# A change to a kernel

A Trainium2 kernel in raw Bass. Each change is traced through the code before it is run; then its result is given, and at the end why.

## The inputs

From the reference program:

~~~python
kernel_name = 'mk_xattn_ffn_d1_seqx_r4_a8d2b6'
~~~

The reference program's inputs, by name, type and shape:

~~~text
x: float32 [16, 256, 256]
ctx_1024: float32 [16, 77, 256]
L0_xattn_w_q: float32 [256, 256]
L0_xattn_b_q: float32 [256]
L0_xattn_w_k: float32 [256, 256]
L0_xattn_b_k: float32 [256]
L0_xattn_w_v: float32 [256, 256]
L0_xattn_b_v: float32 [256]
L0_xattn_w_o: float32 [256, 256]
L0_xattn_b_o: float32 [256]
L0_ffn_router_w: float32 [256, 8]
L0_ffn_gate_w: float32 [8, 256, 1024]
L0_ffn_up_w: float32 [8, 256, 1024]
L0_ffn_down_w: float32 [8, 1024, 256]
~~~

## The kernel

This version passes the check below. Parts that the changes do not touch are left out, as marked.

~~~python
from contextlib import ExitStack
import numpy as np
import concourse.bass as bass
from concourse import mybir
from concourse.alu_op_type import AluOpType as ALU
F32 = mybir.dt.float32
F16 = mybir.dt.float16
I32 = mybir.dt.int32
U32 = mybir.dt.uint32
ACT = mybir.ActivationFunctionType
AX = mybir.AxisListType
P = 128
B, S, D = 16, 256, 256
KS = 77
H, DK = 16, 16
E, F = 8, 1024
T = B * S
KC = D // P
NT = S // P
FC = F // P
HG = 4
UNITS = NT * H // HG
VW = DK + 1
EPS = 1e-5
WS = 32.0
S_SCALE = 1.0 / (WS * WS * 4.0)
H_DOWN = 1.0 / 256.0
TS = 256
PAD = 2 * TS
REGION = T + PAD
RW = D + E + 1
WCOLS = 3 * KC * F
PIECE = 512
PIECES = WCOLS // PIECE
STEPS = FC // 2
RSQRT_SEED = 0x5F3759DF
LN_STEPS = 1 + 3 + 9 + 1
LOW_ON_ACT = (1, 2, 3, 4, 5, 6)
ROUTE = 3
STAGES = 6
SCATTER = 2 * NT * 16
LOW = -3.0e38
class At:
    def __init__(self, plus, reg=None, times=0):
        self.plus, self.reg, self.times = plus, reg, times
    def __add__(self, n):
        return At(self.plus + n, self.reg, self.times)
    def __sub__(self, n):
        return self + (-n)
    def value(self, per, k=0):
        n = per * self.plus + k
        return n if self.reg is None else self.reg * (per * self.times) + n
def after(eng, sem, value):
    if not isinstance(value, int) or value > 0:
        eng.wait_ge(sem, value)
def apart(eng, passed):
    eng.sem_inc(passed, 1)
def build(nc, x, ctx_t, w_q, b_q, w_k, b_k, w_v, b_v, w_o, b_o, router_w, gate_w, up_w, down_w, out):
    rows_dram = nc.dram_tensor("expert_rows", (E * REGION, RW), F32, kind="Internal").ap()
    x_tiles = x.rearrange("(b t p) d -> b p t d", t=NT, p=P)
    out_tiles = out[0:T, :].rearrange("(b t p) d -> b p t d", t=NT, p=P)
    with ExitStack() as stack:
        def sb(name, shape, dt=F32):
            return stack.enter_context(nc.sbuf_tensor(name, shape, dt))
        def bank(name):
            return stack.enter_context(nc.psum_tensor(name, [P, 512], F32))
        def sem(name):
            return stack.enter_context(nc.semaphore(name))
        ident = sb("ident", [P, P])
        ident16 = sb("ident16", [P, P], F16)
        before = sb("before", [P, P], F16)
# ... lines 72 to 91 left out
        bo = sb("bo", [P, D])
        xin = sb("xin", [P, NT, D])
        xn = sb("xn", [P, NT, D])
        ln_stats = sb("ln_stats", [P, 2 * NT, 6])
# ... lines 96 to 111 left out
        v_parts = sb("v_parts", [KS, 2, 2, H, VW], F16)
        row_max = sb("row_max", [P, 2, HG])
        probs = sb("probs", [P, 2, HG, KS])
        pt_hi = sb("pt_hi", [KS, 2, HG * P], F16)
        pt_lo = sb("pt_lo", [KS, 2, HG * P], F16)
        inv_sum = sb("inv_sum", [P, H])
        att = sb("att", [P, NT, D])
        at_hi = sb("at_hi", [P, KC, S], F16)
        at_lo = sb("at_lo", [P, KC, S], F16)
        xres = sb("xres", [P, NT, D])
        x2 = sb("x2", [P, NT, D])
        x2n = sb("x2n", [P, NT, D])
        x2t = sb("x2t", [P, KC, 2, S], F16)
        rows = sb("rows", [P, 2, NT, RW])
        expl = sb("expl", [P, NT, E])
# ... lines 127 to 162 left out
        banks = [bank(f"bank{n}") for n in range(8)]
        ps_score = [banks[0], banks[1]]
        ps_probs = [banks[2], banks[3]]
        ps_att, ps_a, ps_r, ps_c = banks[4:8]
# ... lines 167 to 182 left out
        const_ready = sem("const_ready")
        x_in = sem("x_in")
        xres_in = sem("xres_in")
        cx_in = sem("cx_in")
# ... lines 187 to 201 left out
        s_made = sem("s_made")
        max_ready = sem("max_ready")
        shifted = sem("shifted")
        exp_ready = sem("exp_ready")
# ... lines 206 to 217 left out
        xb_ready = sem("xb_ready")
        x2_ready = sem("x2_ready")
        x_summed = sem("x_summed")
        x2_summed = sem("x2_summed")
        ln = sem("ln")
        x2n_ready = sem("x2n_ready")
# ... lines 224 to 231 left out
        shift_ready = sem("shift_ready")
        expl_ready = sem("expl_ready")
        both_ready = sem("both_ready")
        ranks_made = sem("ranks_made")
        cw_ready = sem("cw_ready")
        slots_ready = sem("slots_ready")
        row_hi_ready = sem("row_hi_ready")
        row_ready = sem("row_ready")
# ... lines 240 to 262 left out
        def load_expert(eng, e):
            for m, w in enumerate((gate_w, up_w)):
                eng.dma_start(e_stage[:, m * KC * F:(m + 1) * KC * F].rearrange("p (c f) -> p c f", c=KC),
                              w[bass.ds(e, 1), :, :].rearrange("a (c p) f -> p (a c) f", p=P)).then_inc(e_in, 16)
            eng.dma_start(e_stage[:, 2 * KC * F:].rearrange("p (c d) -> p c d", c=FC),
                          down_w[bass.ds(e, 1), :, :].rearrange("a (c p) d -> p (a c) d", p=P)).then_inc(e_in, 16)
        def batches(eng, body):
            for first in range(STAGES):
                body(*[At(first - stage) if first >= stage else None for stage in range(STAGES)])
            with eng.Fori(0, (B - STAGES) // 2) as k:
                for odd in range(2):
                    body(*[At(STAGES + odd - stage, k, 2) for stage in range(STAGES)])
            for first in range(B, B + STAGES - 1):
                body(*[At(first - stage) if first - stage < B else None for stage in range(STAGES)])
        def unit(c, b, a, u):
            at, v = (c, u + UNITS) if u < 0 else (b, u) if u < UNITS else (a, u - UNITS)
            return (at, v) if at else None
        def low_done(eng, i, u):
            back, v = divmod(u, UNITS)
            on_act = v in LOW_ON_ACT
            done = [w for w in range(v + 1) if (w in LOW_ON_ACT) == on_act]
            per = len(LOW_ON_ACT) if on_act else UNITS - len(LOW_ON_ACT)
            after(eng, lo_by_act if on_act else lo_by_dve, i.value(per, per * back + len(done)))
        def of_act(u):
            return len([w for w in LOW_ON_ACT if w <= u])
        def experts(eng, body):
            with eng.Fori(0, E // 2) as pair:
                for parity in range(2):
                    e = pair * 2 + parity
                    n = eng.value_load(tiles_i[0:1, bass.ds(e, 1)], min_val=2, max_val=T // TS)
                    first = eng.value_load(base_i[0:1, bass.ds(e, 1)], min_val=0, max_val=2 * T // TS + E)
                    body(e, parity, first, n)
        @block.sync
        def _(sp):
            for n, w in enumerate((w_q, w_k, w_v, w_o)):
                sp.dma_start(w_stage[:, n, :, :], w.rearrange("(c p) e -> p c e", p=P)).then_inc(w_in, 16)
            sp.dma_start(xin[:], x_tiles[0]).then_inc(x_in, 16)
            sp.dma_start(cx[:], ctx_t[0].rearrange("(c p) k -> p c k", p=P)).then_inc(cx_in, 16)
            sp.dma_start(bq[:], b_q).then_inc(r_in, 16)
# ... lines 302 to 307 left out
            def load_a(j):
                after(sp, xn_ready, j.value(NT))
                sp.dma_start(xin[:], x_tiles[bass.ds(j.value(1), 1)].rearrange("a p t d -> p (a t) d")).then_inc(x_in, 16)
                after(sp, cx_lo_ready, j.value(1))
                sp.dma_start(cx[:], ctx_t[bass.ds(j.value(1), 1)].rearrange("a (c p) k -> p (a c) k", p=P)).then_inc(cx_in, 16)
            def store_c(j):
                after(sp, x2_ready, j.value(1, 1))
                sp.dma_start(out_tiles[bass.ds(j.value(1), 1)].rearrange("a p t d -> p (a t) d"), x2[:]).then_inc(x2_out, 16)
            def load_c(j):
                after(sp, x2_ready, j.value(1))
                sp.dma_start(xres[:], x_tiles[bass.ds(j.value(1), 1)].rearrange("a p t d -> p (a t) d")).then_inc(xres_in, 16)
            load_a(At(1))
# ... lines 320 to 328 left out
            def pad_expert(e):
                at = sp.value_load(pad_i[0:1, bass.ds(e, 1)], min_val=0, max_val=E * REGION - PAD)
                for half in range(PAD // TS):
                    sp.dma_start(rows_dram[bass.ds(at + half * TS, TS), :].rearrange("(s p) w -> p s w", p=P),
                                 pads[:]).then_inc(pad_out, 16)
# ... lines 334 to 337 left out
            def tiles(e, parity, first, n):
                sp.wait_ge(pad_out, e * (16 * PAD // TS) + 16 * PAD // TS)
                apart(sp, passed)
                with sp.Fori(0, n) as j:
                    sp.wait_ge(raw_free, first + j + 1)
                    sp.dma_start(raw[:], rows_dram[bass.ds(e * REGION + j * TS, TS), :].rearrange(
                        "(s p) w -> p s w", p=P)).then_inc(raw_in, 16)
                pad_expert((e + 1) % E)
# ... lines 346 to 356 left out
        def _(pe):
            def three(dst, a_hi, a_lo, b_hi, b_lo, chunks):
                for c in range(chunks):
                    pe.matmul(dst, a_hi(c), b_hi(c), start=c == 0, stop=False)
                    pe.matmul(dst, a_hi(c), b_lo(c), start=False, stop=False)
                    mm = pe.matmul(dst, a_lo(c), b_hi(c), start=False, stop=c == chunks - 1)
                return mm
            def turn_x(j):
                after(pe, xn_ready, j.value(NT, NT))
                after(pe, kv_full, j.value(KC + 1, KC + 1))
                for t in range(NT):
                    for c in range(KC):
                        mm = pe.transpose(ps_a[:, c * S + t * P:c * S + (t + 1) * P], xn[:, t, c * P:(c + 1) * P], ident[:])
                mm.then_inc(xt_turned, 1)
            def project_kv(j):
                after(pe, cx_lo_ready, j.value(1, 1))
                after(pe, q_lo_ready, j.value(KC))
                for m in range(KC):
                    three(ps_a[:, m * KS:(m + 1) * KS],
                          lambda c: w_hi[:, 1, c, m * P:(m + 1) * P], lambda c: w_lo[:, 1, c, m * P:(m + 1) * P],
                          lambda c: cx_hi[:, c, :], lambda c: cx_lo[:, c, :], KC)
                three(ps_a[0:KS, KC * KS:KC * KS + D], lambda c: cx_hi[:, c, :], lambda c: cx_lo[:, c, :],
                      lambda c: w_hi[:, 2, c, :], lambda c: w_lo[:, 2, c, :], KC).then_inc(kv_made, 1)
            def project_q(j):
                after(pe, xt_lo_ready, j.value(1, 1))
                for m in range(KC):
                    mm = three(ps_a[:, m * S:(m + 1) * S],
                               lambda c: w_hi[:, 0, c, m * P:(m + 1) * P], lambda c: w_lo[:, 0, c, m * P:(m + 1) * P],
                               lambda c: xt_hi[:, c, :], lambda c: xt_lo[:, c, :], KC)
                mm.then_inc(q_made, 1)
            def score(i, par, u):
                t, v = divmod(u, UNITS // NT)
                m, half = divmod(v, 2)
                if u == 0:
                    after(pe, q_lo_ready, i.value(KC, KC))
                    after(pe, kd_hi_ready, i.value(1, 1))
                    after(pe, kd_lo_ready, i.value(1, 1))
                after(pe, shifted, i.value(UNITS, u - 1))
                keys = [k_diag[:, par, l, m, half * HG:(half + 1) * HG, :].rearrange("p h k -> p (h k)") for l in range(2)]
                three(ps_score[u % 2][:, 0:HG * KS],
                      lambda c: q_hi[:, par, m, t * P:(t + 1) * P], lambda c: q_lo[:, par, m, t * P:(t + 1) * P],
                      lambda c: keys[0], lambda c: keys[1], 1).then_inc(s_made, 1)
            def turn_probs(i, u):
                after(pe, exp_ready, i.value(UNITS, u + 1))
                low_done(pe, i, u - 2)
                for h in range(HG):
                    mm = pe.matmul(ps_probs[u % 2][0:KS, h * P:(h + 1) * P], probs[:, u % 2, h, :], ident[:], is_transpose=True,
                                   start=h == 0, stop=h == HG - 1)
                mm.then_inc(p_turned, 1)
            def take_high(i, u):
                after(pe, pt_hi_ready, i.value(UNITS, u + 1))
                pe.matmul(ps_probs[u % 2][0:KS, :], minus16[0:KS, 0:KS], pt_hi[:, u % 2, :],
                          start=False, stop=True, skip_group_check=True).then_inc(p_rest, 1)
            def weigh_values(i, par, u):
# ... lines 411 to 415 left out
                low_done(pe, i, u)
                for g in range(HG):
                    h = v * HG + g
                    mm = three(ps_att[:, h * VW:(h + 1) * VW],
                               lambda c: pt_hi[:, u % 2, g * P:(g + 1) * P], lambda c: pt_lo[:, u % 2, g * P:(g + 1) * P],
                               lambda c: v_parts[:, par, 0, h, :], lambda c: v_parts[:, par, 1, h, :], 1)
                mm.then_inc(pv_made, 1)
            def turn_att(j):
                after(pe, att_ready, j.value(NT, NT))
                after(pe, x2_ready, j.value(1))
                for t in range(NT):
                    for c in range(KC):
                        mm = pe.transpose(ps_c[:, c * S + t * P:c * S + (t + 1) * P], att[:, t, c * P:(c + 1) * P], ident[:])
                mm.then_inc(at_turned, 1)
            def project_o(j):
                after(pe, at_lo_ready, j.value(1, 1))
                for t in range(NT):
                    mm = three(ps_c[:, t * D:(t + 1) * D],
                               lambda c: at_hi[:, c, t * P:(t + 1) * P], lambda c: at_lo[:, c, t * P:(t + 1) * P],
                               lambda c: w_hi[:, 3, c, :], lambda c: w_lo[:, 3, c, :], KC)
                mm.then_inc(o_made, 1)
            def turn_x2(r, par):
                after(pe, row_ready, r.value(2, 2))
                after(pe, slots_ready, r.value(1))
                parts = rows[:, par, :, 0:D].bitcast(F16)
                for c in range(KC):
                    for l in range(2):
                        for t in range(NT):
                            mm = pe.transpose(ps_x2t[:, c, l, t * P:(t + 1) * P],
                                              parts[:, t, l * D + c * P:l * D + (c + 1) * P], ident16[:])
                mm.then_inc(x2_turned, 1)
            def router(r):
                after(pe, x2t_ready, r.value(1, 1))
                for t in range(NT):
                    mm = three(ps_logits[:, t, :],
                               lambda c: x2t[:, c, 0, t * P:(t + 1) * P], lambda c: x2t[:, c, 1, t * P:(t + 1) * P],
                               lambda c: r_hi[:, c, :], lambda c: r_lo[:, c, :], KC)
                mm.then_inc(logits_made, 1)
            def ranks(r):
                after(pe, both_ready, r.value(1, 1))
                pe.matmul(ps_ranks[0], before[:], both16[:, 0, :], start=True, stop=True)
                pe.matmul(ps_ranks[1], before[:], both16[:, 1, :], start=True, stop=False)
                pe.matmul(ps_ranks[1], ones16[:], both16[:, 0, :], start=False, stop=True)
                pe.matmul(ps_ranks[2], ones16[:], both16[:, 0, :], start=True, stop=False)
                pe.matmul(ps_ranks[2], ones16[:], both16[:, 1, :], start=False, stop=True).then_inc(ranks_made, 1)
            pe.wait_ge(const_ready, 10)
            pe.wait_ge(w_lo_ready, 5)
            def body(n, a, b, c, r, z):
                extra = {0: [(z, ranks)],
                         1: [(a, turn_x), (c, turn_att)],
                         3: [(a, project_q), (c, project_o)],
                         4: [(r, lambda r: turn_x2(r, r.plus % 2))],
                         5: [(r, router)],
                         7: [(n, project_kv)]}
                for u in range(UNITS):
                    if at := unit(c, b, a, u + 2):
                        score(at[0], at[0].plus % 2, at[1])
                    if (at := unit(c, b, a, u - 1)) and at[1] in LOW_ON_ACT:
                        take_high(*at)
                    if at := unit(c, b, a, u - 2):
                        weigh_values(at[0], at[0].plus % 2, at[1])
                    if b:
                        turn_probs(b, u)
                    for at, stage in extra.get(u, []):
                        if at:
                            stage(at)
            batches(pe, body)
            def turn_rows(g):
                pe.wait_ge(raw_in, g * 16 + 16)
                parts = raw[:, :, 0:D].bitcast(F16)
                for c in range(KC):
                    for s in range(2):
                        for l in range(2):
                            mm = pe.transpose(ps_xt[c][:, l, s * P:(s + 1) * P],
                                              parts[:, s, l * D + c * P:l * D + (c + 1) * P], ident16[:])
                mm.then_inc(xg_turned, 1)
            def gate_up(g, parity, s):
                if s == 0:
                    pe.wait_ge(xg_act, g + 1)
                    pe.wait_ge(xg_vec, g + 1)
                if s >= 2:
                    pe.wait_ge(h_ready, g * STEPS + (s - 1))
                for k in range(2):
                    f = 2 * s + k
                    for m, dst in ((0, ps_gate[s % 2]), (1, ps_up[s % 2])):
                        at = lambda c: m * KC * F + c * F + f * P
                        mm = three(dst[:, k * TS:(k + 1) * TS],
                                   lambda c: e_hi[:, parity, at(c):at(c) + P], lambda c: e_lo[:, parity, at(c):at(c) + P],
                                   lambda c: xg[:, c, 0, :], lambda c: xg[:, c, 1, :], KC)
                mm.then_inc(gu_made, 1)
            def down(g, parity, s):
                pe.wait_ge(h_lo_ready, g * STEPS + (s + 1))
                if s == 0:
                    pe.wait_ge(y_ready, g * 2 + 1)
# ... lines 510 to 523 left out
            def tile(g, parity, parity_after):
                gate_up(g, parity, 1)
                down(g, parity, 0)
                gate_up(g, parity, 2)
                down(g, parity, 1)
                turn_rows(g + 1)
                gate_up(g, parity, 3)
                down(g, parity, 2)
                gate_up(g + 1, parity_after, 0)
                down(g, parity, 3)
            def tiles(e, parity, first, n):
                rest = pe.value_load(rest_i[0:1, bass.ds(e, 1)], min_val=1, max_val=T // TS - 1)
                last = pe.value_load(last_i[0:1, bass.ds(e, 1)], min_val=1, max_val=2 * T // TS + 2 * E)
                with pe.Fori(0, rest) as j:
                    tile(pe.snap(first + j), parity, parity)
                pe.wait_ge(e_lo_ready, e * PIECES + 2 * PIECES)
                tile(last, parity, 1 - parity)
            experts(pe, tiles)
        @block.scalar
        def _(act):
# ... lines 544 to 549 left out
            def split_x(j):
                after(act, xt_turned, j.value(1, 1))
                after(act, q_made, j.value(1))
                act.activation(xt_hi[:].rearrange("p c s -> p (c s)"), ps_a[:], ACT.Copy).then_inc(xt_hi_ready, 1)
            def split_q(j, par):
                after(act, q_made, j.value(1, 1))
                after(act, s_made, j.value(UNITS, -UNITS))
                for m in range(KC):
                    act.activation(q_hi[:, par, m, :], ps_a[:, m * S:(m + 1) * S], ACT.Identity,
                                   bias=bq32[:, m:m + 1]).then_inc(q_hi_ready, 1)
            def exponentials(i, u):
                after(act, shifted, i.value(UNITS, u + 1))
                act.activation(probs[:, u % 2, :, :], probs[:, u % 2, :, :], ACT.Exp, scale=S_SCALE).then_inc(exp_ready, 1)
            def split_probs(i, u):
                after(act, p_turned, i.value(UNITS, u + 1))
                after(act, pv_made, i.value(UNITS, u - 1))
                act.activation(pt_hi[:, u % 2, :], ps_probs[u % 2][0:KS, :], ACT.Copy).then_inc(pt_hi_ready, 1)
            def split_att(j):
                after(act, at_turned, j.value(1, 1))
                after(act, o_made, j.value(1))
                act.activation(at_hi[:].rearrange("p c s -> p (c s)"), ps_c[:], ACT.Copy).then_inc(at_hi_ready, 1)
            def copy_x2(r):
                after(act, x2_turned, r.value(1, 1))
                act.activation(x2t[:].rearrange("p c l s -> p (c l s)"), ps_x2t[:].rearrange("p c l s -> p (c l s)"),
                               ACT.Copy).then_inc(x2t_ready, 1)
            def router_exp(r):
                after(act, shift_ready, r.value(1, 1))
                act.activation(expl[:], expl[:], ACT.Exp, scale=1.0 / WS).then_inc(expl_ready, 1)
            def low_probs(i, u):
                after(act, p_rest, i.value(len(LOW_ON_ACT), of_act(u)))
                act.activation(pt_lo[:, u % 2, :], ps_probs[u % 2][0:KS, :], ACT.Copy).then_inc(lo_by_act, 1)
            def norm(j, which, src, dst, used, per, ready, m):
                after(act, ln, m.value(LN_STEPS, LN_STEPS))
                after(act, used, j.value(per))
                for t in range(NT):
                    at = which * NT + t
                    act.activation(dst[:, t, :], src[:, t, :], ACT.Identity, bias=ln_bias[:, at:at + 1],
                                   scale=ln_rstd[:, at:at + 1]).then_inc(ready, 1)
            def body(n, a, b, c, r, z):
                m = a or (r and r + 3)
                extra = {0: [(a, lambda j: norm(j, 0, xin, xn, xt_turned, 1, xn_ready, m))],
                         1: [(a, split_x), (c, split_att)],
                         2: [(r, lambda j: norm(j, 1, x2, x2n, row_ready, 2, x2n_ready, m))],
                         4: [(a, lambda j: split_q(j, j.plus % 2)), (r, copy_x2)],
                         7: [(r, router_exp)]}
                for u in range(UNITS):
                    if b:
                        split_probs(b, u)
                    if (at := unit(c, b, a, u - 1)) and at[1] in LOW_ON_ACT:
                        low_probs(*at)
                    if at := unit(c, b, a, u + 1):
                        exponentials(*at)
                    for at, stage in extra.get(u, []):
                        if at:
                            stage(at)
            batches(act, body)
            def split_weights(e, parity, n):
                cols = slice(n * PIECE, (n + 1) * PIECE)
                act.activation(e_hi[:, parity, cols], e_stage[:, cols], ACT.Copy, scale=WS).then_inc(e_hi_ready, 1)
            act.wait_ge(e_in, 48)
            for n in range(PIECES):
                split_weights(0, 0, n)
            act.wait_ge(e_lo_ready, PIECES)
            load_expert(act, 1)
            act.wait_ge(xg_turned, 1)
            act.activation(xg[:, 0, :, :], ps_xt[0], ACT.Copy).then_inc(xg_act, 1)
            def silu_step(g, s):
                act.wait_ge(gu_made, g * STEPS + (s + 1))
                if s == STEPS - 1:
                    act.wait_ge(xg_turned, g + 2)
                    act.activation(xg[:, 0, :, :], ps_xt[0], ACT.Copy).then_inc(xg_act, 1)
                act.activation(g_act[:, s % 2, :], ps_gate[s % 2][:], ACT.Silu, scale=1.0 / WS).then_inc(silu_ready, 1)
                act.wait_ge(h_ready, g * STEPS + (s + 1))
                act.activation(h_hi[:, 2 * s:2 * s + 2, :].rearrange("p f t -> p (f t)"), h_full[:, s % 2, :],
                               ACT.Copy).then_inc(h_hi_ready, 1)
            def tile(g, e, parity, prepare):
                for n, s in enumerate((1, 2, 3, 0)):
                    silu_step(g if s else g + 1, s)
                    if prepare:
                        if n == 0:
                            act.wait_ge(e_in, e * 48 + 96)
                        for piece in range(3 * n, 3 * n + 3):
                            split_weights(e + 1, 1 - parity, piece)
            silu_step(0, 0)
            def tiles(e, parity, first, n):
                tile(first, e, parity, True)
                act.wait_ge(e_lo_ready, e * PIECES + 2 * PIECES)
                load_expert(act, (e + 2) % E)
                with act.Fori(1, n) as j:
                    tile(act.snap(first + j), e, parity, False)
# ... lines 640 to 642 left out
        def _(dve):
            def twos(ap):
                return ap.unsqueeze(2)
            for n in range(4):
                dve.wait_ge(w_hi_ready, n + 1)
# ... lines 648 to 653 left out
            for full, scaled in ((bq, bq32), (bk, bk32), (bv, bv32)):
                dve.tensor_scalar(scaled[:], full[:], WS, None, ALU.mult).then_inc(bias_ready, 1)
            dve.memset(ln_mv[:], 0.0).then_inc(bias_ready, 1)
            dve.wait_ge(const_ready, 10)
            dve.tensor_copy(expert_f[:], expert_i[:]).then_inc(bias_ready, 1)
            dve.tensor_copy(next_row[:], region_i[:]).then_inc(bias_ready, 1)
            dve.wait_ge(bias_ready, 6)
            def sum_x(j, which, src, come, per, ready):
                after(dve, come, j.value(per, per))
                for t in range(NT):
                    ins = dve.bn_stats(ln_stats[:, which * NT + t, :], src[:, t, :])
                ins.then_inc(ready, 1)
            def statistics(m, n, c):
                cols = slice(0 if n else NT, 2 * NT if c else NT)
                var, tmp, rstd, bias, mv = ln_var[:, cols], ln_tmp[:, cols], ln_rstd[:, cols], ln_bias[:, cols], ln_mv[:, cols, :]
                done = 0
                def step(ins):
                    nonlocal done
                    ins.then_inc(ln, 1)
                    done += 1
                def settle():
                    after(dve, ln, m.value(LN_STEPS, done))
                if n:
                    after(dve, x_summed, n.value(1, 1))
                if c:
                    after(dve, x2_summed, c.value(1, 1))
                apart(dve, passed)
                for at in range(2 * NT)[cols]:
                    ins = dve.bn_aggr(ln_mv[:, at, :], ln_stats[:, at, :])
                step(ins)
                yield
                settle()
                step(dve.tensor_scalar(var, mv[:, :, 1], EPS, None, ALU.add))
                yield
                settle()
                step(dve.tensor_scalar(tmp.bitcast(I32), var.bitcast(I32), 1, None, ALU.logical_shift_right))
                yield
                settle()
                if n:
                    after(dve, xn_ready, n.value(NT))
                if c:
                    after(dve, x2n_ready, c.value(NT))
                step(dve.tensor_scalar(rstd.bitcast(I32), tmp.bitcast(I32), -1.0, float(RSQRT_SEED), ALU.mult, ALU.add))
                for _ in range(3):
                    yield
                    settle()
                    step(dve.tensor_tensor(tmp, rstd, rstd, ALU.mult))
                    yield
                    settle()
                    step(dve.scalar_tensor_tensor(tmp, tmp, -0.5, var, ALU.mult, ALU.mult))
                    yield
                    settle()
                    step(dve.scalar_tensor_tensor(rstd, tmp, 1.5, rstd, ALU.add, ALU.mult))
                yield
                settle()
                step(dve.scalar_tensor_tensor(bias, mv[:, :, 0], -1.0, rstd, ALU.mult, ALU.mult))
                assert done == LN_STEPS
            def low_x(j):
                after(dve, xt_hi_ready, j.value(1, 1))
                dve.tensor_tensor(xt_lo[:].rearrange("p c s -> p (c s)"), ps_a[:], xt_hi[:].rearrange("p c s -> p (c s)"),
                                  ALU.subtract).then_inc(xt_lo_ready, 1)
            def full_kv(j):
                after(dve, kv_made, j.value(1, 1))
                after(dve, k_part, j.value(2))
                after(dve, v_part, j.value(2))
                for m in range(KC):
                    dve.tensor_scalar(k_full[:, m, :], ps_a[:, m * KS:(m + 1) * KS], bk32[:, m:m + 1], None,
                                      ALU.add).then_inc(kv_full, 1)
                dve.tensor_tensor(v_full[:], ps_a[0:KS, KC * KS:KC * KS + D], bv32[:], ALU.add).then_inc(kv_full, 1)
            def spread_keys(j, par):
                after(dve, k_part, j.value(2, 2))
                heads = P // DK
                dve.tensor_tensor(k_diag[:, par, 0], k_parts[:, 0].unsqueeze(2).broadcast_to([P, KC, heads, KS]),
                                  head_mask[:].unsqueeze(1).unsqueeze(3).broadcast_to([P, KC, heads, KS]),
                                  ALU.mult).then_inc(kd_hi_ready, 1)
            def low_q(j, par):
                after(dve, q_hi_ready, j.value(KC, KC))
                for m in range(KC):
                    dve.scalar_tensor_tensor(q_lo[:, par, m, :], ps_a[:, m * S:(m + 1) * S], bq32[:, m:m + 1],
                                             q_hi[:, par, m, :], ALU.add, ALU.subtract).then_inc(q_lo_ready, 1)
            def shift(i, u, between):
                after(dve, s_made, i.value(UNITS, u + 1))
                scores = ps_score[u % 2][:, 0:HG * KS].rearrange("p (h k) -> p h k", h=HG)
                dve.tensor_reduce(row_max[:, u % 2, :], scores, AX.X, ALU.max).then_inc(max_ready, 1)
                between()
                after(dve, max_ready, i.value(UNITS, u + 1))
                after(dve, p_turned, i.value(UNITS, u - 1))
                dve.tensor_tensor(probs[:, u % 2, :, :], scores, twos(row_max[:, u % 2, :]).broadcast_to([P, HG, KS]),
                                  ALU.subtract).then_inc(shifted, 1)
                between()
            def low_probs(i, u):
                after(dve, pt_hi_ready, i.value(UNITS, u + 1))
                dve.tensor_tensor(pt_lo[:, u % 2, :], ps_probs[u % 2][0:KS, :], pt_hi[:, u % 2, :],
                                  ALU.subtract).then_inc(lo_by_dve, 1)
            def normalize(i, t):
                heads = ps_att[:, 0:H * VW].rearrange("p (h w) -> p h w", h=H)
                after(dve, pv_made, i.value(UNITS, (t + 1) * UNITS // NT))
                dve.reciprocal(inv_sum[:], heads[:, :, DK]).then_inc(inv_ready, 1)
                after(dve, inv_ready, i.value(NT, t + 1))
                after(dve, at_turned, i.value(1))
                dve.tensor_tensor(att[:, t, :].rearrange("p (h w) -> p h w", h=H), heads[:, :, 0:DK],
                                  twos(inv_sum[:]).broadcast_to([P, H, DK]), ALU.mult).then_inc(att_ready, 1)
            def low_att(j):
                after(dve, at_hi_ready, j.value(1, 1))
                dve.tensor_tensor(at_lo[:].rearrange("p c s -> p (c s)"), ps_c[:], at_hi[:].rearrange("p c s -> p (c s)"),
                                  ALU.subtract).then_inc(at_lo_ready, 1)
            def residual(j):
                after(dve, o_made, j.value(1, 1))
                after(dve, xb_ready, j.value(1, 1))
                after(dve, x2_out, j.value(16))
                after(dve, x2n_ready, j.value(NT))
                dve.scalar_tensor_tensor(x2[:].rearrange("p t d -> p (t d)"), ps_c[:], 1.0 / (WS * WS),
                                         xres[:].rearrange("p t d -> p (t d)"), ALU.mult, ALU.add).then_inc(x2_ready, 1)
            def wide(ap):
                return ap.unsqueeze(2).broadcast_to([P, NT, E])
            def route_top(r):
                done = 0
                def step(ins):
                    nonlocal done
                    ins.then_inc(route, 1)
                    done += 1
                def settle():
                    after(dve, route, r.value(ROUTE, done))
                after(dve, logits_made, r.value(1, 1))
                apart(dve, passed)
                for t in range(NT):
                    ins = dve.max(top[:, t, :], ps_logits[:, t, :])
                step(ins)
                yield
                settle()
                dve.tensor_tensor(expl[:], ps_logits, wide(top[:, :, 0]), ALU.subtract).then_inc(shift_ready, 1)
                apart(dve, passed)
                for t in range(NT):
                    ins = dve.max_index(top_at[:, t, :], top[:, t, :], ps_logits[:, t, :])
                step(ins)
                yield
                settle()
                step(dve.tensor_tensor(pick[:], expert_f[:].unsqueeze(1).unsqueeze(2).broadcast_to([P, NT, 2, E]),
                                       top_at[:, :, 0:2].unsqueeze(3).broadcast_to([P, NT, 2, E]), ALU.is_equal))
                yield
                settle()
                dve.tensor_tensor(both16[:], pick[:, :, 0, :], pick[:, :, 1, :], ALU.add).then_inc(both_ready, 1)
            def combine_weights(r, par):
                after(dve, expl_ready, r.value(1, 1))
                done = 0
                def step(ins):
                    nonlocal done
                    ins.then_inc(route_w, 1)
                    done += 1
                step(dve.tensor_reduce(prob_sum[:], expl[:], AX.X, ALU.add))
                yield
                after(dve, route_w, r.value(3, done))
                step(dve.reciprocal(prob_inv[:], prob_sum[:]))
                yield
                after(dve, route_w, r.value(3, done))
                after(dve, both_ready, r.value(1, 1))
                step(dve.tensor_tensor(weight[:], both16[:], wide(prob_inv[:]), ALU.mult))
                yield
                after(dve, route_w, r.value(3, done))
                after(dve, row_ready, r.value(2, 2))
                dve.tensor_tensor(rows[:, par, :, D:D + E], weight[:], expl[:], ALU.mult).then_inc(cw_ready, 1)
            def take_slots(r, par):
                after(dve, ranks_made, r.value(1, 1))
                done = 0
                def step(ins):
                    nonlocal done
                    ins.then_inc(route_s, 1)
                    done += 1
                def settle():
                    after(dve, route_s, r.value(4, done))
                step(dve.tensor_tensor(slot[:], ps_rank_pair, next_row[:].unsqueeze(1).broadcast_to([P, NT, E]), ALU.add))
                yield
                settle()
                step(dve.tensor_tensor(next_row[:], ps_ranks[NT], next_row[:], ALU.add))
                yield
                settle()
                step(dve.tensor_tensor(slot_of[:], pick[:], slot[:].unsqueeze(2).broadcast_to([P, NT, 2, E]), ALU.mult))
                yield
                settle()
                step(dve.tensor_reduce(slot_f[:], slot_of[:], AX.X, ALU.add))
                yield
                settle()
                dve.tensor_copy(slot_u[:, par, :, :], slot_f[:]).then_inc(slots_ready, 1)
            def body(n, a, b, c, r, z):
                m = n or (c and c + 3)
                under_way = []
                def between():
                    for chain in under_way:
                        next(chain, None)
                def finish(chain):
                    for _ in chain:
                        pass
                def start(chain):
                    under_way.append(chain)
                slots_chain = take_slots(z, z.plus % 2) if z else None
                extra = {0: [(a, full_kv), (z, lambda j: start(combine_weights(j, j.plus % 2)))],
                         1: [(c, lambda j: normalize(j, 1)), (z, lambda j: start(slots_chain))],
                         2: [(a, low_x), (c, low_att)],
                         3: [(n, lambda j: sum_x(j, 0, xin, x_in, 16, x_summed)),
                             (a, lambda j: spread_keys(j, j.plus % 2))],
                         4: [(c, residual), (c, lambda j: sum_x(j, 1, x2, x2_ready, 1, x2_summed)),
                             (m, lambda j: start(statistics(j, n, c)))],
                         5: [(a, lambda j: low_q(j, j.plus % 2)), (b, lambda j: normalize(j, 0))],
                         6: [(z, lambda j: finish(slots_chain)), (r, lambda j: start(route_top(j)))]}
                for u in range(UNITS):
                    if at := unit(c, b, a, u + 1):
                        shift(*at, between)
                    for at, stage in extra.get(u, []):
                        if at:
                            stage(at)
                            between()
                    if (at := unit(c, b, a, u - 1)) and at[1] not in LOW_ON_ACT:
                        low_probs(*at)
                        between()
                while under_way:
                    under_way = [chain for chain in under_way if next(chain, False) is None]
            batches(dve, body)
            dve.wait_ge(slots_ready, B)
            done = 0
            def step(ins):
                nonlocal done
                ins.then_inc(counted, 1)
                done += 1
                dve.wait_ge(counted, done)
            step(dve.tensor_copy(count_f[:], region_i[0:1, :]))
            step(dve.tensor_tensor(count_f[:], next_row[0:1, :], count_f[:], ALU.subtract))
            step(dve.tensor_scalar(tiles_f[:], count_f[:], float(TS - 1), 1.0 / TS, ALU.add, ALU.mult))
            step(dve.tensor_scalar(tiles_f[:], tiles_f[:], (TS - 1) / (2.0 * TS), 2.0, ALU.subtract, ALU.max))
            dve.tensor_copy(tiles_i[:], tiles_f[:]).then_inc(tables_ready, 1)
            dve.tensor_copy(pad_i[:], next_row[0:1, :]).then_inc(tables_ready, 1)
            dve.wait_ge(tables_ready, 2)
            step(dve.tensor_copy(tiles_g[:], tiles_i[:]))
            step(dve.memset(base_a[:], 0.0))
            step(dve.tensor_copy(base_a[:, 1:E], tiles_g[:, 0:E - 1]))
            src, dst = base_a, base_b
            for by in (1, 2, 4):
                step(dve.tensor_copy(dst[:, 0:by], src[:, 0:by]))
                step(dve.tensor_tensor(dst[:, by:E], src[:, by:E], src[:, 0:E - by], ALU.add))
                src, dst = dst, src
            dve.tensor_copy(base_i[:], src[:]).then_inc(tables_ready, 1)
            step(dve.tensor_scalar(rest_f[:], tiles_g[:], -1.0, None, ALU.add))
            dve.tensor_copy(rest_i[:], rest_f[:]).then_inc(tables_ready, 1)
            dve.tensor_tensor(last_i[:], src[:], rest_f[:], ALU.add).then_inc(tables_ready, 1)
            dve.wait_ge(tables_ready, 5)
            def low_weights(e, parity, n):
                cols = slice(n * PIECE, (n + 1) * PIECE)
                dve.wait_ge(e_hi_ready, e * PIECES + (n + 1))
                dve.scalar_tensor_tensor(e_lo[:, parity, cols], e_stage[:, cols], WS, e_hi[:, parity, cols],
                                         ALU.mult, ALU.subtract).then_inc(e_lo_ready, 1)
            dve.memset(w_row[:], 0.0).then_inc(raw_free, 1)
            dve.memset(y_sb[:], 0.0).then_inc(y_ready, 1)
            for n in range(PIECES):
                low_weights(0, 0, n)
            def h_step(g, s):
                if s == STEPS - 1:
                    dve.wait_ge(gu_made, g * STEPS + STEPS)
                    dve.wait_ge(xg_turned, g + 2)
                    dve.tensor_copy(xg[:, 1, :, :], ps_xt[1]).then_inc(xg_vec, 1)
                    take_rows(g + 1)
                dve.wait_ge(silu_ready, g * STEPS + (s + 1))
                dve.scalar_tensor_tensor(h_full[:, s % 2, :], ps_up[s % 2][:], H_DOWN, g_act[:, s % 2, :],
                                         ALU.mult, ALU.mult).then_inc(h_ready, 1)
                dve.wait_ge(h_hi_ready, g * STEPS + (s + 1))
                dve.tensor_tensor(h_lo[:, 2 * s:2 * s + 2, :].rearrange("p f t -> p (f t)"), h_full[:, s % 2, :],
                                  h_hi[:, 2 * s:2 * s + 2, :].rearrange("p f t -> p (f t)"), ALU.subtract).then_inc(h_lo_ready, 1)
            def take_rows(g):
                dve.tensor_copy(tail_in[:], raw[:, :, D:RW]).then_inc(raw_free, 1)
# ... lines 921 to 924 left out
            def tile(g, e, parity, prepare):
                for n, s in enumerate((1, 2, 3, 0)):
                    if s == STEPS - 1:
# ... lines 928 to 931 left out
                        dve.wait_ge(meta_ready, g * 2 + 2)
                    h_step(g if s else g + 1, s)
                    if prepare:
                        for piece in range(3 * n, 3 * n + 3):
# ... lines 936 to 940 left out
            def tiles(e, parity, first, n):
                tile(first, e, parity, True)
                with dve.Fori(1, n) as j:
                    tile(dve.snap(first + j), e, parity, False)
            experts(dve, tiles)
        @block.gpsimd
        def _(pool):
# ... lines 948 to 978 left out
            def split_cx(j):
                after(pool, cx_in, j.value(16, 16))
                after(pool, kv_made, j.value(1))
                apart(pool, passed)
                pool.tensor_copy(cx_hi[:], cx[:]).then_inc(cx_hi_ready, 1)
                after(pool, cx_hi_ready, j.value(1, 1))
                pool.tensor_tensor(cx_lo[:], cx[:], cx_hi[:], ALU.subtract).then_inc(cx_lo_ready, 1)
            def split_kv(j, par):
# ... lines 987 to 998 left out
                pool.tensor_tensor(v_parts[:, par, 1, :, 0:DK], v_heads, v_parts[:, par, 0, :, 0:DK], ALU.subtract).then_inc(v_part, 1)
            def spread_keys(j, par):
                after(pool, k_part, j.value(2, 2))
                heads = P // DK
                pool.tensor_tensor(k_diag[:, par, 1], k_parts[:, 1].unsqueeze(2).broadcast_to([P, KC, heads, KS]),
                                   head_mask[:].unsqueeze(1).unsqueeze(3).broadcast_to([P, KC, heads, KS]),
                                   ALU.mult).then_inc(kd_lo_ready, 1)
            def add_bias(j):
                after(pool, xres_in, j.value(16, 16))
                pool.tensor_tensor(xres[:], xres[:], bo[:].unsqueeze(1).broadcast_to([P, NT, D]), ALU.add).then_inc(xb_ready, 1)
            def make_rows(j, par):
                after(pool, x2n_ready, j.value(NT, NT))
                after(pool, scattered, j.value(SCATTER, -SCATTER))
                parts = rows[:, par, :, 0:D].bitcast(F16)
                apart(pool, passed)
                pool.tensor_copy(parts[:, :, 0:D], x2n[:]).then_inc(row_hi_ready, 1)
                pool.tensor_copy(rows[:, par, :, RW - 1].bitcast(I32), token_i[:]).then_inc(row_ready, 1)
                after(pool, row_hi_ready, j.value(1, 1))
                after(pool, row_ready, j.value(2, 1))
                pool.tensor_tensor(parts[:, :, D:2 * D], x2n[:], parts[:, :, 0:D], ALU.subtract).then_inc(row_ready, 1)
                pool.tensor_scalar(token_i[:], token_i[:], float(S), None, ALU.add).then_inc(token_ready, 1)
                after(pool, token_ready, j.value(1, 1))
            def scatter(r, par):
                after(pool, row_ready, r.value(2, 2))
                after(pool, cw_ready, r.value(1, 1))
                after(pool, slots_ready, r.value(1, 1))
                apart(pool, passed)
                for t in range(NT):
                    for k in range(2):
                        pool.indirect_dma_start(rows_dram, bass.IndirectOffsetOnAxis(slot_u[:, par, t, k:k + 1], 0),
                                                rows[:, par, t, :], None).then_inc(scattered, 16)
            def body(n, a, b, c, r, z):
                if a:
                    split_kv(a, a.plus % 2)
                if r:
                    make_rows(r, r.plus % 2)
                if a:
                    spread_keys(a, a.plus % 2)
                if n:
                    split_cx(n)
                if z:
                    scatter(z, z.plus % 2)
                if b:
                    add_bias(b)
# ... lines 1043 to 1046 left out
            def tiles(e, parity, first, n):
                with pool.Fori(0, n) as j:
                    g = pool.snap(first + j)
                    pool.wait_ge(added, g * 32 + 16)
                    pool.wait_ge(meta_ready, g * 2 + 2)
                    for half in range(2):
                        pool.wait_ge(y_ready, g * 2 + (half + 2))
                        apart(pool, passed)
                        pool.indirect_dma_start(out, bass.IndirectOffsetOnAxis(tok_row[:, half:half + 1], 0),
                                                y_sb[:, half, :], None, compute_op=ALU.add).then_inc(added, 16)
            experts(pool, tiles)
def kernel(**inputs):
# ... lines 1059 to 1075 left out
    args = [nc.dram_tensor(n, a.shape, mybir.dt.from_np(a.dtype), kind="ExternalInput").ap() for n, a in arrays.items()]
    args.append(nc.dram_tensor("out_0", (T + TS, D), F32, kind="ExternalOutput").ap())
    build(nc, *args)
    result = run_bass_kernel_spmd(nc, [arrays], core_ids=[0])
    return result.results[0]["out_0"][0:T].reshape(B, S, D)
~~~

## The check

Each version is built for the chip and then run in the instruction-level simulator with its race detector on. The run must end, and the outputs must be finite and agree with the reference within bounds. A version can fail by a data race, a semaphore race, a deadlock, NaN or inf, wrong values, a read of memory that it has not written, or a refusal by the build. The simulator fills memory that was never written with NaN and refuses most reads of bytes that still belong to an earlier tile. The race detector takes semaphore waits and drains, with what follows from them, as order. Queue order serves between TensorE's matmuls and transposes, except in the row-tile case below; on another engine it does not order a compute instruction's write after an earlier compute instruction's read, whatever the distance. It also counts as data races, when nothing orders them, two engines on one PSUM bank and 32-partition quadrant, reads included; two matmuls from different row tiles of one tiling mode into one bank and quadrant; and two Pool instructions in which different Q7 cores both read or both write the same 16 partitions, the cores being counted from each operand's start partition. A wait on an engine's compute instruction covers its earlier compute instructions. Most reads of SBUF or PSUM bytes last written under another tensor's name are refused, padding included.

## Change 1, to the kernel above

~~~diff
--- before.py
+++ after.py
@@ -463,7 +463,8 @@
             def body(n, a, b, c, r, z):
                 extra = {0: [(z, ranks)],
                          1: [(a, turn_x), (c, turn_att)],
-                         3: [(a, project_q), (c, project_o)],
+                         2: [(a, project_q)],
+                         3: [(c, project_o)],
                          4: [(r, lambda r: turn_x2(r, r.plus % 2))],
                          5: [(r, router)],
                          7: [(n, project_kv)]}
@@ -590,7 +591,8 @@
                 extra = {0: [(a, lambda j: norm(j, 0, xin, xn, xt_turned, 1, xn_ready, m))],
                          1: [(a, split_x), (c, split_att)],
                          2: [(r, lambda j: norm(j, 1, x2, x2n, row_ready, 2, x2n_ready, m))],
-                         4: [(a, lambda j: split_q(j, j.plus % 2)), (r, copy_x2)],
+                         3: [(a, lambda j: split_q(j, j.plus % 2))],
+                         4: [(r, copy_x2)],
                          7: [(r, router_exp)]}
                 for u in range(UNITS):
                     if b:
@@ -731,16 +733,16 @@
                 for m in range(KC):
                     dve.scalar_tensor_tensor(q_lo[:, par, m, :], ps_a[:, m * S:(m + 1) * S], bq32[:, m:m + 1],
                                              q_hi[:, par, m, :], ALU.add, ALU.subtract).then_inc(q_lo_ready, 1)
-            def shift(i, u, between):
+            def scores(u):
+                return ps_score[u % 2][:, 0:HG * KS].rearrange("p (h k) -> p h k", h=HG)
+            def maximum(i, u):
                 after(dve, s_made, i.value(UNITS, u + 1))
-                scores = ps_score[u % 2][:, 0:HG * KS].rearrange("p (h k) -> p h k", h=HG)
-                dve.tensor_reduce(row_max[:, u % 2, :], scores, AX.X, ALU.max).then_inc(max_ready, 1)
-                between()
+                dve.tensor_reduce(row_max[:, u % 2, :], scores(u), AX.X, ALU.max).then_inc(max_ready, 1)
+            def shift(i, u):
                 after(dve, max_ready, i.value(UNITS, u + 1))
                 after(dve, p_turned, i.value(UNITS, u - 1))
-                dve.tensor_tensor(probs[:, u % 2, :, :], scores, twos(row_max[:, u % 2, :]).broadcast_to([P, HG, KS]),
+                dve.tensor_tensor(probs[:, u % 2, :, :], scores(u), twos(row_max[:, u % 2, :]).broadcast_to([P, HG, KS]),
                                   ALU.subtract).then_inc(shifted, 1)
-                between()
             def low_probs(i, u):
                 after(dve, pt_hi_ready, i.value(UNITS, u + 1))
                 dve.tensor_tensor(pt_lo[:, u % 2, :], ps_probs[u % 2][0:KS, :], pt_hi[:, u % 2, :],
@@ -845,26 +847,44 @@
                         pass
                 def start(chain):
                     under_way.append(chain)
+                weights_chain = combine_weights(z, z.plus % 2) if z else None
                 slots_chain = take_slots(z, z.plus % 2) if z else None
-                extra = {0: [(a, full_kv), (z, lambda j: start(combine_weights(j, j.plus % 2)))],
-                         1: [(c, lambda j: normalize(j, 1)), (z, lambda j: start(slots_chain))],
-                         2: [(a, low_x), (c, low_att)],
-                         3: [(n, lambda j: sum_x(j, 0, xin, x_in, 16, x_summed)),
-                             (a, lambda j: spread_keys(j, j.plus % 2))],
-                         4: [(c, residual), (c, lambda j: sum_x(j, 1, x2, x2_ready, 1, x2_summed)),
-                             (m, lambda j: start(statistics(j, n, c)))],
-                         5: [(a, lambda j: low_q(j, j.plus % 2)), (b, lambda j: normalize(j, 0))],
-                         6: [(z, lambda j: finish(slots_chain)), (r, lambda j: start(route_top(j)))]}
+                inner = {2: [(a, low_x)],
+                         3: [(n, lambda j: sum_x(j, 0, xin, x_in, 16, x_summed))],
+                         4: [(c, residual)]}
+                outer = {0: [(a, full_kv)],
+                         1: [(c, lambda j: normalize(j, 1))],
+                         2: [(c, low_att)],
+                         3: [(a, lambda j: spread_keys(j, j.plus % 2))],
+                         4: [(c, lambda j: sum_x(j, 1, x2, x2_ready, 1, x2_summed)), (a, lambda j: low_q(j, j.plus % 2))],
+                         5: [(b, lambda j: normalize(j, 0)), (z, lambda j: finish(weights_chain)), (z, lambda j: finish(slots_chain))]}
+                starts = {0: [(z, lambda j: start(weights_chain))],
+                          2: [(z, lambda j: start(slots_chain))],
+                          5: [(m, lambda j: start(statistics(j, n, c)))],
+                          6: [(r, lambda j: start(route_top(j)))],
+                          }
                 for u in range(UNITS):
-                    if at := unit(c, b, a, u + 1):
-                        shift(*at, between)
-                    for at, stage in extra.get(u, []):
+                    for at, stage in starts.get(u, []):
+                        if at:
+                            stage(at)
+                    following = unit(c, b, a, u + 1)
+                    if following:
+                        maximum(*following)
+                        between()
+                    if (at := unit(c, b, a, u - 1)) and at[1] not in LOW_ON_ACT:
+                        low_probs(*at)
+                        between()
+                    for at, stage in inner.get(u, []):
                         if at:
                             stage(at)
                             between()
-                    if (at := unit(c, b, a, u - 1)) and at[1] not in LOW_ON_ACT:
-                        low_probs(*at)
+                    if following:
+                        shift(*following)
                         between()
+                    for at, stage in outer.get(u, []):
+                        if at:
+                            stage(at)
+                            between()
                 while under_way:
                     under_way = [chain for chain in under_way if next(chain, False) is None]
             batches(dve, body)
~~~

### Trace

1. Diff, in order.
   - PE `body`: `project_q` (reads xt_hi/xt_lo, writes ps_a, increments q_made) moves from u=3 to u=2. `project_o` stays at 3.
   - ACT `body`: `split_q` (reads ps_a, writes q_hi) moves from 4 to 3. `copy_x2` stays at 4.
   - DVE: `shift` is split into `maximum` (row_max, max_ready) and `shift` (probs, shifted). A helper `scores(u)` returns the ps_score view.
   - DVE `body`: low_probs(u-1) and the inner stages (low_x, sum_x of x, residual) now come between `maximum` and `shift`. The outer stages follow `shift`. low_q goes from 5 to 4, the slots chain starts at 2, its finish moves from 6 to 5, a weights finish is added, statistics start at 5, and route_top starts at the head of 6.

2. Constants: UNITS = 2*16/4 = 8. In a full trip with n=10, the others are a=9, b=8, c=7, r=6, z=5. LOW_ON_ACT leaves only units 0 and 7 to DVE.

3. Does project_q at PE u=2 deadlock with DVE? It waits `xt_lo_ready` ≥ a+1, from low_x in DVE u=2.
   - DVE reaches low_x after maximum(3), which needs s_made for unit 3, scored at PE u=1.
   - low_x needs xt_hi_ready from ACT u=1, whose split_x needs xt_turned from PE u=1. ACT's exponentials(2) before it needs shift(2), in DVE u=1.
   - turn_x needs kv_full, from full_kv in DVE u=0, and xn_ready, from ACT u=0.

   Nothing in this chain needs PE past u=2. Afterwards shift(3) wants p_turned ≥ 8b+2, meaning unit 1, turned at PE u=1. PE u=3 then scores unit 5 after shifted ≥ 8b+4, which is unit 3. No cycle.

4. Is ps_a safe with the earlier q stage? The order is turn_x, split_x (xt_hi_ready), low_x (xt_lo_ready), project_q (q_made), split_q (q_hi_ready), low_q (q_lo_ready), then project_kv for n, which waits `q_lo_ready` ≥ 2n, all of a's. Then comes kv_made, full_kv and the next turn_x, behind kv_full. Each access by another engine follows a completion wait, so the bank never has two users.

   xt_hi is overwritten only after q_made ≥ j. xt_lo follows through xt_hi_ready.

5. Is q_hi/q_lo overwritten while c is still being scored? a and c share a parity. split_q waits s_made ≥ 8a-8 = 8(c+1), all of c's scores, and low_q waits for q_hi_ready behind that. PE uses a's queries first at u=6, after q_lo_ready ≥ 2a+2, which DVE u=4 supplies. Ordered.

6. Is row_max reused too early? maximum(u+1) overwrites what shift(u-1) read, and DVE queue order does not order a write after a read. shift(u) waited max_ready for maximum(u), issued after shift(u-1), and a wait on an engine's compute instruction covers its earlier compute instructions. The read is therefore complete.

   ps_score[(u+1)%2] is rewritten by score(u+3), which waits for shift(u+1). Both DVE reads precede that increment, so the wider gap is harmless. probs is still guarded by p_turned ≥ 8i+u-1, which covers unit u-2.

7. Does low_probs before shift close a cycle? DVE u=1 low_probs(0) waits for ACT split_probs(0) at u=0. That wants turn_probs(0) at PE u=0 and pv_made ≥ 8b-1, given by weigh of c's unit 6 at PE u=0. DVE u=0 low_probs(c,7) needs the previous trip's ACT u=7. Neither needs the pending shift(2) or shift(1).

8. Residual before shift(5): it waits o_made from PE u=3. project_o needs at_lo_ready from DVE u=2, and that PE trip needs exp_ready of unit 3, behind shift(3). xb_ready was raised in Pool's previous trip and x2n_ready ≥ 2c comes from ACT u=2. The store of c-1 follows its own x2_ready. Part of the sync body is left out, but every printed producer of these waits precedes shift(5).

   sum_x(x) before shift(4): the printed load_a needs xn_ready of a (ACT u=0) and an earlier cx_lo_ready. It does not need shift(4).

9. Slots chain against PE: turn_x2(r) at PE u=4 waits slots_ready ≥ r, which is z's. normalize(b,0) at DVE u=5 needs pv_made of unit 3, weighed at PE u=5. Can DVE reach normalize before finishing the slots, its finish being listed after it?

   Five `next` calls are needed. In a full trip u=2 gives four (maximum, low_x, shift, low_att) and maximum(4) at u=3 gives the fifth. At first=17 (b=15, c=14, r=13, z=12), u=2 gives three and u=3 two more. Both are before u=5.

   At first=18 (c=15) fewer calls occur: low_att, residual, sum_x, then the finish at u=5. b is None there, so normalize(b,0) is absent; the same holds at 19. The first trip with z is first=5, and it has every stage. This suspicion closes on the counts.

10. Is the first slots call early enough? It waits ranks_made from PE u=0, whose both_ready came from the previous DVE drain. The weights chain starts before maximum(1) and waits expl_ready from ACT's previous u=7. At most that waits for shift_ready, which route_top raised before the drain ended.

11. route_top from the head of u=6: its first call, after maximum(7), waits logits_made from PE u=5. That router needs x2t_ready from ACT u=4, and PE u=5 needs shifted of unit 5 and exp_ready of unit 5, supplied by DVE u=4 and ACT u=4. weigh(3) uses ACT's low half; its omitted lines are not judged. maximum(7) itself needs score(7), at PE u=5 before router. No dependence on shift(7).

12. Could route_top overwrite z's data? expl, pick and both16 are written only after both chains are finished at u=5, and after `settle` on a route step issued later than their reads. PE's ranks read of both16 is covered by ranks_made, taken in take_slots. The declarations of ps_logits and ps_ranks are left out; printed guards are both_ready before ranks and slots_ready before turn_x2.

    rows[:, par, :, D:D+E] keeps its row_ready wait, and scatter still waits cw_ready.

13. Statistics from u=5: sum_x for x2 is at outer 4 and raises x2_summed first; x is summed at 3. The generator needs 14 calls and the final `while under_way` completes it, keeping LN_STEPS=14. In trip 0 no unit follows, so the drain runs all of it. rstd still waits xn_ready and x2n_ready. Exhausted generators return the default in `between`, so a finished chain is not reissued.

14. Operands and space do not change. Increments per semaphore are unchanged too, so the B=16 totals, such as slots_ready ≥ 16, still hold.

15. Weighing: no race, cycle or stale read was found. The riskiest change is the slots chain against `after(pe, slots_ready, r.value(1))`, closed by five `between` calls before normalize at u=5. For memory, the early project_q on ps_a is closed by `after(pe, xt_lo_ready, j.value(1, 1))`. The omitted sync lines leave a small doubt. The forecast is a pass.

Verdict before the run: it passes the check (chance of passing: 91 in 100).

### Result

The version passed the check.

## Why change 1 passed

A near version failed with a data race:

~~~text
RaceCondition: Single-core race (core 0)
READ(expl) without proper synchronization with prior op WRITE(expl) which is Activation instruction #517, but this READ is only synchronized with Activation instructions through #516.
Prior Instruction I-4363 : ACT Activation wait:S[shift_ready]>=16 out=[dt.float32@expl_set:[[16, 128], [1, 16]]] in=[dt.float32@expl_set:[[16, 128], [1, 16]], 0, 0.03125, 0] func=ActivationFunctionType.Exp  update:S[expl_ready]++1
[cut]
~~~

From that version to this one:

~~~diff
--- before.py
+++ after.py
@@ -848,4 +848,5 @@
                 def start(chain):
                     under_way.append(chain)
+                weights_chain = combine_weights(z, z.plus % 2) if z else None
                 slots_chain = take_slots(z, z.plus % 2) if z else None
                 inner = {2: [(a, low_x)],
@@ -857,7 +858,6 @@
                          3: [(a, lambda j: spread_keys(j, j.plus % 2))],
                          4: [(c, lambda j: sum_x(j, 1, x2, x2_ready, 1, x2_summed)), (a, lambda j: low_q(j, j.plus % 2))],
-                         5: [(b, lambda j: normalize(j, 0))],
-                         5: [(b, lambda j: normalize(j, 0)), (z, lambda j: finish(slots_chain))]}
-                starts = {0: [(z, lambda j: start(combine_weights(j, j.plus % 2)))],
+                         5: [(b, lambda j: normalize(j, 0)), (z, lambda j: finish(weights_chain)), (z, lambda j: finish(slots_chain))]}
+                starts = {0: [(z, lambda j: start(weights_chain))],
                           2: [(z, lambda j: start(slots_chain))],
                           5: [(m, lambda j: start(statistics(j, n, c)))],
~~~

The easiest break is in a tail trip. At first=19, `n`, `a`, `b` and `c` are None, r=15 and z=14, so few stages call `between`. What keeps it right is `(z, lambda j: finish(weights_chain))` at u=5, before `route_top` starts at u=6.

The near version lacked that finish. By the code, the weights chain starts at u=0 without a `between`. Its first call comes only after `finish(slots_chain)` at u=5. In the drain the chains then alternate: reciprocal, `dve.max`; weight product, `dve.tensor_tensor(expl[:], ps_logits, ...)` with `shift_ready`; then the fourth weights call reads `expl`. That read wants row 14's exponentials, and its chain waited only for `expl_ready` of 15, while ACT rewrites `expl` for row 15.

The message fits: the prior write is the Exp with `wait:S[shift_ready]>=16`, Activation #517, and the read is ordered only through #516. The reader is not named; it is likely this last product. The deciding rule is in the message: a read must be synchronized with the prior write.

The kernel before the change was protected by counts. Each start sat in `extra`, followed by `between()`, giving four weights calls before `route_top`'s first. Now an explicit finish does this in every trip with z.

On a chip. No chip run of this version is shown, and a pass in the simulator leaves that open.

The trace in hindsight. The forecast was right. Step 12 decided it: `expl`, `pick` and `both16` are rewritten only after both chains finish at u=5. It gave the general reason without running the tail trip first=19, where the near version breaks. Step 15 named the slots chain as the riskiest change, while the near run points to the weights chain.

Step 10 is false in one detail: "whose both_ready came from the previous DVE drain". In a full trip `route_top` gets four calls, after maximum and shift at u=6 and at u=7, and the fourth issues `both_ready`, before the drain. The ordering it supports still holds.

Steps 8, 11, 12 and 15 noted left-out lines; the pass settles those doubts for the simulator's check only.

To carry over. When interleaved instruction chains are advanced by calls made between pipeline stages, and a change moves their starts or those calls, count the calls in the tail trips where most stages are absent, and check that a chain reading a shared buffer ends before the next chain rewrites it.
